# Moving the per-unit weight-remainder subtractions (`wi_rest`, `wo_rest`) of the expert loop from GpSimd to the Vector engine

A Trainium2 kernel in raw Bass, reviewed for correctness before it was run.

## The reference

~~~python
import numpy as np
import jax
import jax.numpy as jnp
def _softmax(x, axis=-1):
    return jax.nn.softmax(x, axis=axis)
def _gelu(x):
    return jax.nn.gelu(x, approximate=True)
def _silu(x):
    return jax.nn.silu(x)
def _sigmoid(x):
    return jax.nn.sigmoid(x)
def _layernorm(x, axis=-1, eps=1e-05):
    m = jnp.mean(x, axis=axis, keepdims=True)
    v = jnp.var(x, axis=axis, keepdims=True)
    return (x - m) / jnp.sqrt(v + eps)
def _scatter_add(tgt, idx, src, axis=0):
    return tgt.at[idx].add(src)
def _segment_sum(src, seg, n):
    return jax.ops.segment_sum(src, seg, n)
kernel_name = 'mk_cond_resid_d2_seqx_r4_dbf965'
def setup_inputs(seed: int=0):
    np.random.seed(seed)
    _w = jnp.asarray
    def _rec_inputs():
        import jax
        import jax.numpy as jnp
        _rk = jax.random.key(seed)
        x = 7.22e-05 + 1 * jax.random.normal(jax.random.fold_in(_rk, 1), (8, 512, 256), jnp.float32)
        _lenS = 512 - jax.random.randint(jax.random.fold_in(_rk, 7), (8,), 0, max(1, 512 // 4) + 1, jnp.int32)
        _lenS2 = 512 - jax.random.randint(jax.random.fold_in(_rk, 8), (8,), 0, max(1, 512 // 4) + 1, jnp.int32)
        condB_tauraws = -5.74692 + 0.777674 * jax.random.normal(jax.random.fold_in(_rk, 11), (8,), jnp.float32)
        cond_256 = -0.000235209 + 0.019331 * jax.random.normal(jax.random.fold_in(_rk, 12), (8, 64), jnp.float32)
        condB_bn2 = jnp.zeros((8,), jnp.float32)
        cond_1024 = -4.10585e-05 + 0.0199478 * jax.random.normal(jax.random.fold_in(_rk, 14), (8, 256), jnp.float32)
        itok_B_0_2 = jax.random.randint(jax.random.fold_in(_rk, 15), (8,), 0, 3, jnp.int32)
        return (x, condB_tauraws, cond_256, condB_bn2, cond_1024, itok_B_0_2)
    x, condB_tauraws, cond_256, condB_bn2, cond_1024, itok_B_0_2 = _rec_inputs()
    def _L0_cond_setup():
        import jax, jax.numpy as jnp
        import numpy as np
        import math
        B, T, E, D = (4, 512, 256, 4)
        def _tau_init(t):
            a = 0.1 ** (1.0 / max(t - 1, 1))
            tt = -math.log(max(a, 1e-10))
            return math.log(math.exp(tt) - 1 + 1e-10)
        def causal_ema(b, tau_raw):
            alpha = jnp.exp(-jax.nn.softplus(tau_raw)).astype(b.dtype)
            def step(h, bt):
                h = alpha * h + bt
                return (h, h)
            h0 = jnp.zeros((b.shape[0], b.shape[2]), b.dtype)
            _, hs = jax.lax.scan(step, h0, jnp.swapaxes(b, 0, 1))
            return jnp.swapaxes(hs, 0, 1)
        key = jax.random.key(seed)
        ks = jax.random.split(key, 10)
        s = 0.02
        return {'x': jax.random.normal(ks[0], (B, T, E), jnp.float32), 'tau_ctx': jnp.float32(_tau_init(max(T // 2, 4))), 'tau_raws': jnp.array([_tau_init(max(T // 2 ** i, 2)) for i in range(D)], jnp.float32), 'Wg': jax.random.normal(ks[1], (E, 2 * E), jnp.float32) * s, 'bg': jnp.full((E,), -0.5, jnp.float32), 'Wn1': jax.random.normal(ks[2], (E // 4, E), jnp.float32) * s, 'bn1': jnp.zeros((E // 4,), jnp.float32), 'Wn2': jax.random.normal(ks[3], (D, E // 4), jnp.float32) * s, 'bn2': jnp.zeros((D,), jnp.float32), 'blend': jax.random.normal(ks[4], (D, E), jnp.float32) * s, 'Wsoma': jax.random.normal(ks[5], (E, E), jnp.float32) * s, 'bsoma': jnp.zeros((E,), jnp.float32), 'Wtemp': jax.random.normal(ks[6], (E, E), jnp.float32) * s, 'btemp': jnp.zeros((E,), jnp.float32), 'Wout': jax.random.normal(ks[7], (E, E), jnp.float32) * s, 'gamma': jnp.ones((E,), jnp.float32), 'beta': jnp.zeros((E,), jnp.float32)}
    _L0_cond_all = _L0_cond_setup()
    _L0_cond_in = {k: v for k, v in _L0_cond_all.items() if k in ('tau_ctx', 'Wg', 'bg', 'Wn1', 'bn1', 'Wsoma', 'bsoma', 'Wtemp', 'btemp', 'Wout', 'gamma', 'beta')}
    del _L0_cond_all
    def _L1_cond_setup():
        import jax, jax.numpy as jnp
        import numpy as np
        B, S, D, F, E = (8, 256, 256, 1024, 4)
        def _dense(x, wi, wo):
            return jax.nn.relu(x @ wi) @ wo
        key = jax.random.key(seed)
        ks = jax.random.split(key, 10)
        scale = 0.02
        return {'hidden_states': jax.random.normal(ks[0], (B, S, D), jnp.float32), 'type_idx': jax.random.randint(ks[1], (B,), 0, 3, jnp.int32), 'expert_wi': jax.random.normal(ks[2], (E, D, F), jnp.float32) * scale, 'expert_wo': jax.random.normal(ks[3], (E, F, D), jnp.float32) * scale, 'share_wi': jax.random.normal(ks[4], (3, D, F), jnp.float32) * scale, 'share_wo': jax.random.normal(ks[5], (3, F, D), jnp.float32) * scale, 'gate_vecs': jnp.array([[0.22, 0.22, 0.2, 0.2], [0.2, 0.22, 0.22, 0.2], [0.2, 0.2, 0.22, 0.22]], jnp.float32), 'gate_w1': jax.random.normal(ks[6], (4 * D, D), jnp.float32) * scale, 'gate_w2': jax.random.normal(ks[7], (D, 4), jnp.float32) * scale}
    _L1_cond_all = _L1_cond_setup()
    _L1_cond_in = {k: v for k, v in _L1_cond_all.items() if k in ('expert_wi', 'expert_wo', 'share_wi', 'share_wo', 'gate_vecs', 'gate_w1', 'gate_w2')}
    del _L1_cond_all
    return {'x': x, 'condB_tauraws': condB_tauraws, 'cond_256': cond_256, 'condB_bn2': condB_bn2, 'cond_1024': cond_1024, 'itok_B_0_2': itok_B_0_2, 'L0_cond_tau_ctx': _L0_cond_in['tau_ctx'], 'L0_cond_Wg': _L0_cond_in['Wg'], 'L0_cond_bg': _L0_cond_in['bg'], 'L0_cond_Wn1': _L0_cond_in['Wn1'], 'L0_cond_bn1': _L0_cond_in['bn1'], 'L0_cond_Wsoma': _L0_cond_in['Wsoma'], 'L0_cond_bsoma': _L0_cond_in['bsoma'], 'L0_cond_Wtemp': _L0_cond_in['Wtemp'], 'L0_cond_btemp': _L0_cond_in['btemp'], 'L0_cond_Wout': _L0_cond_in['Wout'], 'L0_cond_gamma': _L0_cond_in['gamma'], 'L0_cond_beta': _L0_cond_in['beta'], 'L1_cond_expert_wi': _L1_cond_in['expert_wi'], 'L1_cond_expert_wo': _L1_cond_in['expert_wo'], 'L1_cond_share_wi': _L1_cond_in['share_wi'], 'L1_cond_share_wo': _L1_cond_in['share_wo'], 'L1_cond_gate_vecs': _L1_cond_in['gate_vecs'], 'L1_cond_gate_w1': _L1_cond_in['gate_w1'], 'L1_cond_gate_w2': _L1_cond_in['gate_w2']}
def reference(x, condB_tauraws, cond_256, condB_bn2, cond_1024, itok_B_0_2, L0_cond_tau_ctx, L0_cond_Wg, L0_cond_bg, L0_cond_Wn1, L0_cond_bn1, L0_cond_Wsoma, L0_cond_bsoma, L0_cond_Wtemp, L0_cond_btemp, L0_cond_Wout, L0_cond_gamma, L0_cond_beta, L1_cond_expert_wi, L1_cond_expert_wo, L1_cond_share_wi, L1_cond_share_wo, L1_cond_gate_vecs, L1_cond_gate_w1, L1_cond_gate_w2):
    import jax
    import jax.numpy as jnp
    def _L0_cond_ref(x, tau_ctx, tau_raws, Wg, bg, Wn1, bn1, Wn2, bn2, blend, Wsoma, bsoma, Wtemp, btemp, Wout, gamma, beta):
        import jax, jax.numpy as jnp
        import numpy as np
        import math
        B, T, E, D = (4, 512, 256, 4)
        def _tau_init(t):
            a = 0.1 ** (1.0 / max(t - 1, 1))
            tt = -math.log(max(a, 1e-10))
            return math.log(math.exp(tt) - 1 + 1e-10)
        def causal_ema(b, tau_raw):
            alpha = jnp.exp(-jax.nn.softplus(tau_raw)).astype(b.dtype)
            def step(h, bt):
                h = alpha * h + bt
                return (h, h)
            h0 = jnp.zeros((b.shape[0], b.shape[2]), b.dtype)
            _, hs = jax.lax.scan(step, h0, jnp.swapaxes(b, 0, 1))
            return jnp.swapaxes(hs, 0, 1)
        ctx = causal_ema(x, tau_ctx)
        gate_in = jnp.concatenate([x, ctx], axis=-1)
        wg = jax.nn.sigmoid(jnp.einsum('btc,ec->bte', gate_in, Wg) + bg)
        gated = x * wg
        h1 = jax.nn.gelu(jnp.einsum('btc,hc->bth', x, Wn1) + bn1, approximate=False)
        mod = 0.5 + jax.nn.sigmoid(jnp.einsum('bth,dh->btd', h1, Wn2) + bn2)
        traces = jax.vmap(lambda tau, m: causal_ema(gated * m[..., None], tau))(tau_raws, jnp.moveaxis(mod, -1, 0))
        blend_w = jax.nn.softmax(blend, axis=0)
        temporal = jnp.einsum('dbtc,dc->btc', traces, blend_w)
        gate = jax.nn.sigmoid(jnp.einsum('btc,ec->bte', temporal, Wtemp) + btemp)
        soma = jax.nn.gelu(jnp.einsum('btc,ec->bte', x, Wsoma) + bsoma, approximate=False)
        out = jnp.einsum('btc,ec->bte', soma * gate, Wout)
        mu = out.mean(-1, keepdims=True)
        var = out.var(-1, keepdims=True)
        return (out - mu) / jnp.sqrt(var + 1e-05) * gamma + beta
    def _L1_cond_ref(hidden_states, type_idx, expert_wi, expert_wo, share_wi, share_wo, gate_vecs, gate_w1, gate_w2):
        import jax, jax.numpy as jnp
        import numpy as np
        B, S, D, F, E = (8, 256, 256, 1024, 4)
        def _dense(x, wi, wo):
            return jax.nn.relu(x @ wi) @ wo
        s0 = _dense(hidden_states, share_wi[0], share_wo[0])
        s1 = _dense(hidden_states, share_wi[1], share_wo[1])
        s2 = _dense(hidden_states, share_wi[2], share_wo[2])
        idx_a = type_idx
        idx_b = type_idx + 1
        out_a = jnp.einsum('bsf,bfd->bsd', jax.nn.relu(jnp.einsum('bsd,bdf->bsf', hidden_states, expert_wi[idx_a])), expert_wo[idx_a])
        out_b = jnp.einsum('bsf,bfd->bsd', jax.nn.relu(jnp.einsum('bsd,bdf->bsf', hidden_states, expert_wi[idx_b])), expert_wo[idx_b])
        p = jax.nn.softmax(gate_vecs / 0.1, axis=-1)
        wa = p[type_idx, idx_a][:, None, None]
        wb = p[type_idx, idx_b][:, None, None]
        expert_out = out_a * wa + out_b * wb
        gi = jnp.concatenate([expert_out[:, 0], s0[:, 0], s1[:, 0], s2[:, 0]], axis=-1)
        g = jax.nn.softmax(jax.nn.relu(gi @ gate_w1) @ gate_w2, axis=-1)
        out = expert_out * g[:, 0, None, None] + s0 * g[:, 1, None, None] + s1 * g[:, 2, None, None] + s2 * g[:, 3, None, None]
        return out
    x = x + _L0_cond_ref(x, L0_cond_tau_ctx, condB_tauraws, L0_cond_Wg, L0_cond_bg, L0_cond_Wn1, L0_cond_bn1, cond_256, condB_bn2, cond_1024, L0_cond_Wsoma, L0_cond_bsoma, L0_cond_Wtemp, L0_cond_btemp, L0_cond_Wout, L0_cond_gamma, L0_cond_beta)
    x = x + _L1_cond_ref(x, itok_B_0_2, L1_cond_expert_wi, L1_cond_expert_wo, L1_cond_share_wi, L1_cond_share_wo, L1_cond_gate_vecs, L1_cond_gate_w1, L1_cond_gate_w2)
    return x
_drawn_inputs = setup_inputs
def setup_inputs(seed=0):
    import zlib
    import numpy as np
    out = dict(_drawn_inputs(seed))
    spreads = {'condB_bn2': (0.0, 2.0),
     'L0_cond_bg': (-0.5, 0.6),
     'L0_cond_bn1': (0.0, 2.0),
     'L0_cond_bsoma': (0.0, 0.1),
     'L0_cond_btemp': (0.0, 0.336),
     'L0_cond_gamma': (1.0, 0.2),
     'L0_cond_beta': (0.0, 0.1)}
    factors = {'condB_tauraws': 8.0,
     'cond_256': 8.0,
     'cond_1024': 44.502,
     'L0_cond_Wn1': 8.0,
     'L1_cond_expert_wi': 4.935,
     'L1_cond_expert_wo': 4.151,
     'L1_cond_gate_vecs': 40.102,
     'L1_cond_gate_w1': 8.0,
     'L1_cond_gate_w2': 8.0}
    for name, (base, spread) in spreads.items():
        noise = np.random.default_rng([zlib.crc32(name.encode()), seed]).standard_normal(out[name].shape)
        drawn = base * np.exp(spread * noise) if base else spread * noise
        out[name] = jnp.asarray(drawn.astype(out[name].dtype))
    for name, factor in factors.items():
        out[name] = (out[name] * factor).astype(out[name].dtype)
    return out
~~~

## The kernel before

This version passed the check below.

Parts that the change does not touch are left out, as marked.

~~~python
from contextlib import ExitStack
import numpy as np
import concourse.bass as bass
from concourse import mybir
ALU = mybir.AluOpType
ACT = mybir.ActivationFunctionType
F32 = mybir.dt.float32
F32R = mybir.dt.float32r
I32 = mybir.dt.int32
AX_X = mybir.AxisListType.X
P = 128
B, T, E = 8, 512, 256
CT = E // P
D = 8
H1 = P // 2
F = 1024
NE = 4
NS = 3
TYPES = 3
FFNS = NS + 2
UF = F // 2
UT = UF // P
UNITS = FFNS * F // UF
TPF = F // P
SLOTS = FFNS * TPF
LAG = 2
NU = 4
TT = T // P
LN_EPS = 1e-5
W_N1, W_N2, W_GATE, W_SOMA, W_TEMP, W_OUT, W_ALL = np.cumsum(
    [0, CT * P, P, 2 * CT * E, CT * E, CT * E, CT * E]).tolist()
W_PARTS = (slice(0, W_GATE), slice(W_GATE, W_SOMA), slice(W_SOMA, W_ALL))
(C_BG, C_BSOMA, C_BTEMP, C_GAMMA, C_BETA, C_BN1, C_BN2, C_BLEND, C_TAU, C_GV, C_ALL) = np.cumsum(
    [0, CT, CT, CT, CT, CT, 1, 1, CT * D, D + 1, TYPES * NE]).tolist()
PLAN_TENSOR = {
# ... lines 36 to 38 left out
PLAN_SCALAR = {
# ... lines 40 to 43 left out
PLAN_VECTOR = {
# ... lines 45 to 52 left out
PLAN_SYNC = {
    3: ["mod"], 4: ["modb0", "modb1"], 8: ["store"], 10: ["modb2"], 14: ["modb3"], 33: ["next_x"],
}
PLANS = {"sync": PLAN_SYNC, "tensor": PLAN_TENSOR, "scalar": PLAN_SCALAR, "vector": PLAN_VECTOR, "gpsimd": {}}
def from_slot(plan, first, head):
    return {**head, **{k: names for k, names in plan.items() if k >= first}}
FIRST_PLANS = {
# ... lines 60 to 66 left out
FILLERS = {"x": 10, "out": 3, "normed1": 2, "x2": 7, "gate": 5, "mix": 20}
OPEN_SPREAD = 2
OPEN_VECTOR_INPUTS = {0: 0, 1: 1, 4: 3, 6: 5}
GATE_PART_SLOT = 33
MIX_ORDER = (1, 2, 3, 0)
HALF = T // 2
FINAL_OWN = P
AUX_BANKS = {"mod_hidden": (0,), "mod": (1,), "gate_hidden": (0,)}
GATING = {"gate_hidden", "gate_logits", "gate_exp", "gate_part", "gate_soft",
          "mix0", "mix1", "mix2", "mix3", "store"}
def later(count):
    return not isinstance(count, int) or count > 0
def final(f):
    return isinstance(f, int) and f == B - 1
class Period:
    def __init__(self, n, f, n_parity, f_parity, aux_before, plans=PLANS):
# ... lines 83 to 90 left out
    def steps(self, engine, slot):
        for name in self.plans[engine].get(slot, ()):
            if (self.f if name in GATING else self.n) is not None:
                yield name
def build(nc, x, w_ctx, params, types_row, types_all, shared_wi, shared_wo, expert_wi, expert_wo,
          gate_w1, gate_w2, out):
    mod_scratch = nc.dram_tensor("mod_scratch", [D, T], F32, kind="Internal").ap()
    with ExitStack() as ctx:
        def sb(name, shape, dt=F32):
            return ctx.enter_context(nc.sbuf_tensor(name, shape, dt))
        def sem(name):
            return ctx.enter_context(nc.semaphore(name))
        def sems(name, n):
            return [sem(f"{name}{i}") for i in range(n)]
        raw_wi = sb("raw_wi", [P, 2, CT * UF])
        raw_wo = sb("raw_wo", [P, 2, UT * E])
        wi_hi = sb("wi_hi", [P, 2, CT * UF], F32R)
        wi_lo = sb("wi_lo", [P, 2, CT * UF], F32R)
        wo_hi = sb("wo_hi", [P, 2, UT * E], F32R)
        wo_lo = sb("wo_lo", [P, 2, UT * E], F32R)
        hid_hi = sb("hid_hi", [P, NU, T], F32R)
        hid_lo = sb("hid_lo", [P, NU, T], F32R)
# ... lines 113 to 165 left out
        ps_up = [ctx.enter_context(nc.psum_tensor(f"ps_up{i}", [P, T], F32)) for i in range(NU)]
        ps_down = [ctx.enter_context(nc.psum_tensor(f"ps_down{i}", [P, T], F32)) for i in range(CT)]
        ps_aux = [ctx.enter_context(nc.psum_tensor(f"ps_aux{i}", [P, T], F32)) for i in range(2)]
# ... lines 169 to 180 left out
        wo_loaded = sems("wo_loaded", 2)
        wi_hi_ready = sem("wi_hi_ready")
        wo_hi_ready = sem("wo_hi_ready")
        wi_ready = sem("wi_ready")
        wo_ready = sem("wo_ready")
        up_done = sem("up_done")
        hid_hi_ready = sem("hid_hi_ready")
# ... lines 188 to 282 left out
        def y_at(i, parity):
            return 4 if i == 1 and parity else i
        raw_wc = y[:, :, :, :].rearrange("p i c t -> p (i c t)")
        open_modulation = y[:, 1:5, :, :]
# ... lines 287 to 321 left out
        ENGINES = {"sync": nc.sync, "tensor": nc.tensor, "scalar": nc.scalar, "vector": nc.vector,
                   "gpsimd": nc.gpsimd}
        def unit_of(b, u):
            if u >= UNITS:
                b, u = b + 1, u - UNITS
            return b, u, b * UNITS + u, u % 2
        @block.sync
        def _(sp):
            expert = {}
            def load_wi(b, u):
                b, u, count, buf = unit_of(b, u)
                if later(count - 1):
                    sp.wait_ge(wi_ready, count - 1)
                sp.dma_start(raw_wi[:, buf, :], source(shared_wi, expert_wi, b, u)).then_inc(wi_loaded[buf], 16)
            def load_wo(b, u):
                b, u, count, buf = unit_of(b, u)
                if later(count - 1):
                    sp.wait_ge(wo_ready, count - 1)
                sp.dma_start(raw_wo[:, buf, :], source(shared_wo, expert_wo, b, u)).then_inc(wo_loaded[buf], 16)
            def source(shared, experts, b, u):
                ffn, half = u // 2, u % 2
                if ffn < NS:
                    return shared[ffn, half]
                if (ffn, half) == (NS, 0) and shared is shared_wi:
                    at = b if isinstance(b, int) else bass.ds(b, 1)
                    cell = types_sb[0:1, b:b + 1] if isinstance(b, int) else types_sb[0:1, at]
# ... lines 348 to 355 left out
            def mixture(b, k, parity, last):
                m = k // 4
                if k % 4 == 0 and not (last and m + 3 >= UNITS):
                    load_wi(b, m + 3)
                if k % 4 == 1 and not (last and m + 3 >= UNITS):
                    load_wo(b, m + 3)
            def beside(step, k, p):
# ... lines 363 to 368 left out
                elif step.startswith("modb"):
# ... lines 370 to 374 left out
                    sp.dma_start(modb[:, q % 2, :, :], mod_scratch[2 * q:2 * q + 2, :].partition_broadcast(P))\
                        .then_inc(modb_loaded[q % 2], 16)
                elif step == "store" and final(f):
                    for c in range(CT):
                        sp.wait_ge(mixed, f * 8 + 7 + c)
# ... lines 380 to 413 left out
            for _ in drive("sync", mixture, beside):
                pass
            sp.wait_ge(out_stored, (B - 1) * 16)
            for c in range(CT):
                sp.wait_ge(last_stored[c], 16)
        @block.tensor
        def _(pe):
# ... lines 421 to 424 left out
            def up(b, k, parity, tokens=slice(0, T), done=True):
                u, j = k // UT, k % UT
                if k == 0 and tokens.stop == T:
                    pe.wait_ge(x2_split, b + 1)
                if j == 0:
                    pe.wait_ge(wi_ready, b * UNITS + (u + 1))
                ps = ps_up[k % NU][:, tokens]
                for c in range(CT):
                    at = slice(c * UF + j * P, c * UF + (j + 1) * P)
                    mm = product(ps, wi_hi[:, u % 2, at], wi_lo[:, u % 2, at], x2_hi[:, parity, c, tokens],
                                 x2_lo[:, parity, c, tokens], c == 0, c == CT - 1)
                if done:
                    mm.then_inc(up_done, 1)
            def down(b, k):
                u, j = k // UT, k % UT
                ffn = k // TPF
                if j == 0:
                    pe.wait_ge(wo_ready, b * UNITS + (u + 1))
                pe.wait_ge(hid_ready, b * SLOTS + (k + 1))
                for c in range(CT):
                    at = slice(j * E + c * P, j * E + (c + 1) * P)
                    if k % TPF == 0 and ffn == 0 and later(b * 2):
                        pe.wait_ge(experts_ready, b * 2 - (1 - c))
                    if k % TPF == 0 and ffn > 0:
                        pe.wait_ge(y_ready, b * 8 + (2 * ffn - 1 + c))
                    mm = product(ps_down[c][:, :], wo_hi[:, u % 2, at], wo_lo[:, u % 2, at], hid_hi[:, k % NU, :],
                                 hid_lo[:, k % NU, :], k % TPF == 0, k % TPF == TPF - 1)
                mm.then_inc(down_done, 1)
            def mixture(b, k, parity, last):
                if isinstance(b, int) and b == 0 and k == 0:
                    pe.wait_ge(open_modh, 2)
                    pe.wait_ge(open_soma1, CT)
                if k + LAG < SLOTS:
                    up(b, k + LAG, parity)
                elif not last:
                    up(b + 1, k + LAG - SLOTS, 1 - parity)
                down(b, k)
# ... lines 462 to 616 left out
            for _ in way:
                pass
            fill("mix", ps_aux[1])
            pe.wait_ge(experts_ready, B * 2)
# ... lines 621 to 626 left out
        def _(act):
# ... lines 628 to 631 left out
            def wi_round(b, u):
                b, u, count, buf = unit_of(b, u)
                act.wait_ge(wi_loaded[buf], b * (UNITS // 2 * 16) + 16 * (u // 2 + 1))
                if later(count * UT - UT):
                    act.wait_ge(up_done, count * UT - UT)
                hi(wi_hi[:, buf, :], raw_wi[:, buf, :]).then_inc(wi_hi_ready, 1)
            def wo_round(b, u):
                b, u, count, buf = unit_of(b, u)
                act.wait_ge(wo_loaded[buf], b * (UNITS // 2 * 16) + 16 * (u // 2 + 1))
                if later(count * UT - UT):
                    act.wait_ge(down_done, count * UT - UT)
                hi(wo_hi[:, buf, :], raw_wo[:, buf, :]).then_inc(wo_hi_ready, 1)
            def relu(b, k):
                act.wait_ge(up_done, b * SLOTS + (k + 1))
# ... lines 646 to 658 left out
            def mixture(b, k, parity, last):
                if k % TPF == 0 and k > 0:
                    read_out(b, k // TPF - 1, parity)
                if k + LAG < SLOTS:
                    relu(b, k + LAG)
                elif not last:
                    relu(b + 1, k + LAG - SLOTS)
                m = k // 4
                if k % 4 == 0 and not (last and m + 1 >= UNITS):
                    wo_round(b, m + 1)
                if k % 4 == 2 and not (last and m + 2 >= UNITS):
                    wi_round(b, m + 2)
            def beside(step, k, p):
# ... lines 672 to 752 left out
                act.activation(mod[:, :], ps_up[1][0:D, :], ACT.Sigmoid, bias=par[0:D, C_BN2:C_BN2 + 1])\
                    .then_inc(open_modded, 1)
                act.wait_ge(open_modded, 1)
                act.activation(mod[:, :], mod[:, :], ACT.Copy, bias=0.5).then_inc(mod_ready, 1)
                for c in range(CT):
                    act.wait_ge(open_wgate, c + 1)
                    act.activation(gates[:, c, :], ps_aux[c][:, :], ACT.Sigmoid, bias=col(C_BG, c)).then_inc(open_wsig, 1)
                act.wait_ge(blend_ready, CT)
                act.wait_ge(ident_loaded, 16)
                for d in range(D - 1):
                    for c in range(CT):
                        at = d * CT + c
                        act.activation(diag[:, at * P:(at + 1) * P], ident[:, :], ACT.Copy, scale=blend_w[:, c, d:d + 1])\
                            .then_inc(open_diag, 1)
                for c in range(CT):
                    act.wait_ge(open_soma, c + 1)
                    act.activation(soma[:, c, :], ps_up[2 + c][:, :], ACT.Gelu, bias=col(C_BSOMA, c))
                act.wait_ge(warm, 2)
                fetch_table(ACT.Sigmoid)
                wi_round(0, 0)
                act.wait_ge(open_x1, 16)
                hi(both(x2_hi[:, 1, :, :]), both(y[:, 1, :, :])).then_inc(open_x1_hi, 1)
                wo_round(0, 0)
                wi_round(0, 1)
                for c in range(CT):
                    act.wait_ge(open_temp, c + 1)
                    hi(ct_hi[:, c, :], open_traces[(D - 1) % len(open_traces)][:, c, :]).then_inc(open_temp_hi, 1)
                for c in range(CT):
                    act.activation(x2[:, 0, c, :], xt[:, c, :], ACT.Identity, bias=col(C_BETA, c)).then_inc(open_base, 1)
                for c in range(CT):
                    act.wait_ge(open_tgate, c + 1)
                    for h in range(2):
                        act.activation(gates[:, c, half(h)], ps_aux[c][:, half(h)], ACT.Sigmoid, bias=col(C_BTEMP, c))\
                            .then_inc(open_tsig, 1)
                    for h in range(2):
                        act.wait_ge(open_sg, 2 * c + h + 1)
                        hi(xg_hi[:, c, half(h)], gates[:, c, half(h)]).then_inc(open_sg_hi, 1)
                act.wait_ge(warm, 3)
                fetch_table(ACT.Sqrt)
                def x2_round(h):
                    act.wait_ge(x2_ready, h + 1)
                    hi(x2_hi[:, 0, :, half(h)], x2[:, 0, :, half(h)]).then_inc(open_x2_hi, 1)
                for h in range(2):
                    act.wait_ge(open_meanvar, h + 1)
                    act.activation(std[:, 2 * h:2 * h + 2], meanvar[:, 2 * h:2 * h + 2, 1], ACT.Sqrt, bias=eps[:, :])\
                        .then_inc(open_std, 1)
                act.wait_ge(warm, 4)
                fetch_table(ACT.Gelu)
                x2_round(0)
                x2_round(1)
                act.wait_ge(open_x1_done, 3)
                act.activation(modh[:, :], ps_down[1][:, :], ACT.Gelu, bias=col(C_BN1)).then_inc(open_modh, 1)
                act.wait_ge(open_modh, 2)
                hi(modh_hi[:, :], modh[:, :]).then_inc(modh_hi_ready, 1)
                for c in range(CT):
                    act.activation(soma[:, c, :], ps_aux[c][:, :], ACT.Gelu, bias=col(C_BSOMA, c)).then_inc(open_soma1, 1)
            opening()
            relu(0, 0)
            relu(0, 1)
            for _ in drive("scalar", mixture, beside):
                pass
            act.wait_ge(gate_soft, B * 6)
            for i in MIX_ORDER:
                act.activation(final_gates[:, i * P:(i + 1) * P], ident[:, :], ACT.Copy, scale=g[:, i:i + 1])\
                    .then_inc(final_diag, 1)
        @block.vector
        def _(dve):
            def lo(out_ap, in_ap, hi_ap):
                return dve.tensor_tensor(out_ap, in_ap, f32(hi_ap), ALU.subtract)
            def both(t):
                return t[:, :, :].rearrange("p c t -> p (c t)")
            def relu_lo(b, k):
                dve.wait_ge(hid_hi_ready, b * SLOTS + (k + 1))
                dve.scalar_tensor_tensor(hid_lo[:, k % NU, :], ps_up[k % NU][:, :], 0.0, f32(hid_hi[:, k % NU, :]),
                                         ALU.max, ALU.subtract).then_inc(hid_ready, 1)
            def add_expert_b(b, tokens, done, tiles=range(CT)):
                dve.wait_ge(down_done, b * SLOTS + SLOTS)
                dve.wait_ge(y_ready, b * 8 + 8)
                for c in tiles:
                    dve.scalar_tensor_tensor(y[:, 0, c, tokens], ps_down[c][:, tokens], wa_now[:, 1:2], y[:, 0, c, tokens],
                                             ALU.mult, ALU.add).then_inc(done, 1)
            def pick_weights(b):
                if later(b * 2):
                    dve.wait_ge(experts_ready, b * 2)
                source = wab[:, :, b] if isinstance(b, int) else wab[:, :, bass.ds(b, 1)].rearrange("p a o -> p (a o)")
                dve.tensor_copy(wa_now[:, :], source).then_inc(wa_ready, 1)
            def shared_gate_part(b, parity):
                dve.wait_ge(y_ready, b * 8 + 6)
                for i, q in enumerate((2, 3, 4, 5, 6, 7)):
                    first = y[:, y_at(q // 2, parity), q % 2, 0:1]
                    if i == 0:
                        last = dve.tensor_scalar(gpart[:, :], gw1[:, q, :], first, None, ALU.mult)
                    else:
                        dve.wait_ge(gate_part, b * 8 + i)
                        last = dve.scalar_tensor_tensor(gpart[:, :], gw1[:, q, :], first, gpart[:, :], ALU.mult, ALU.add)
                    last.then_inc(gate_part, 1)
            def mixture(b, k, parity, last):
                if k == 0 and not (isinstance(b, int) and b == 0):
                    add_expert_b(b - 1, slice(0, T), experts_ready)
                if k + LAG < SLOTS:
                    relu_lo(b, k + LAG)
                elif not last:
                    relu_lo(b + 1, k + LAG - SLOTS)
                if k == 0:
                    pick_weights(b)
                if k == GATE_PART_SLOT:
                    shared_gate_part(b, parity)
            def mix(f, parity, i):
                at = MIX_ORDER.index(i)
                if at == 0:
                    dve.wait_ge(gate_soft, f * 6 + 6)
                for c in range(CT):
                    if at:
                        dve.wait_ge(mixed, f * 8 + (2 * at - 1 + c))
                    dve.scalar_tensor_tensor(x2[:, parity, c, :], y[:, y_at(i, parity), c, :], g[:, i:i + 1], x2[:, parity, c, :],
                                             ALU.mult, ALU.add).then_inc(mixed, 1)
            def final_mix(parity):
                dve.wait_ge(gate_soft, (B - 1) * 6 + 6)
                dve.wait_ge(experts_ready, B * 2)
                for at, i in enumerate(MIX_ORDER):
                    for c, tokens in ((0, slice(0, T)), (1, slice(0, FINAL_OWN))):
                        if at:
                            dve.wait_ge(mixed, (B - 1) * 8 + (2 * at - 1 + c))
                        dve.scalar_tensor_tensor(x2[:, parity, c, tokens], y[:, y_at(i, parity), c, tokens], g[:, i:i + 1],
                                                 x2[:, parity, c, tokens], ALU.mult, ALU.add).then_inc(mixed, 1)
                dve.wait_ge(final_sum, 1)
                dve.tensor_tensor(x2[:, parity, 1, FINAL_OWN:T], ps_aux[1][:, FINAL_OWN:T], x2[:, parity, 1, FINAL_OWN:T],
                                  ALU.add).then_inc(final_added, 1)
            def beside(step, k, p):
                n, f = p.n, p.f
                if step in ("x_lo", "next_x_lo"):
                    m = n + (step == "next_x_lo")
                    dve.wait_ge(x_hi_ready, m + 1)
                    lo(both(xg_lo), both(xt), both(xg_hi)).then_inc(x_ready, 1)
                elif step in ("ctx_scan", "next_ctx_scan"):
                    m = n + (step == "next_ctx_scan")
                    dve.wait_ge(x_loaded, m * 16 + 16)
                    for c in range(CT):
                        dve.tensor_tensor_scan(ctxt[:, c, :], alpha[:, D:D + 1].broadcast_to([P, T]), xt[:, c, :], 0.0,
                                               ALU.mult, ALU.add).then_inc(ctx_ready, 1)
                elif step in ("ctx_lo", "next_ctx_lo"):
                    m = n + (step == "next_ctx_lo")
                    dve.wait_ge(ctx_hi_ready, m + 1)
                    lo(both(ct_lo), both(ctxt), both(ct_hi)).then_inc(ctx_split, 1)
                elif step == "mod_hidden_lo":
                    dve.wait_ge(modh_hi_ready, n + 1)
                    lo(modh_lo[:, :], modh[:, :], modh_hi[:, :]).then_inc(modh_split, 1)
                elif step == "gated":
                    for c in range(CT):
                        dve.wait_ge(aux_free[c], p.aux[c]["wgate"] + 1)
                        dve.tensor_tensor(gates[:, c, :], gates[:, c, :], xt[:, c, :], ALU.mult).then_inc(gated_ready, 1)
                elif step.startswith("ema_in"):
                    d = int(step[-1])
                    if d == 0:
                        dve.wait_ge(gated_ready, n * 2 + 2)
                    if d % 2 == 0:
                        dve.wait_ge(modb_loaded[d // 2 % 2], (n - 1) * 32 + 16 * (d // 4 + 1))
                    for c in range(CT):
                        if d:
                            dve.wait_ge(ema_sum, (n - 1) * (2 * D) + (2 * d - 1 + c))
                        dve.scalar_tensor_tensor(trace[:, c, :], modb[:, d // 2 % 2, d % 2, :], 0.5, gates[:, c, :],
                                                 ALU.add, ALU.mult).then_inc(ema_in, 1)
                    dve.wait_ge(ema_in, (n - 1) * (2 * D) + (2 * d + 1))
                    dve.tensor_tensor_scan(trace[:, 0, :], alpha[:, d:d + 1].broadcast_to([P, T]), trace[:, 0, :], 0.0,
                                           ALU.mult, ALU.add).then_inc(ema_trace, 1)
                elif step.startswith("ema_out"):
                    d = int(step[-1])
                    dve.wait_ge(ema_in, (n - 1) * (2 * D) + (2 * d + 2))
                    dve.tensor_tensor_scan(trace[:, 1, :], alpha[:, d:d + 1].broadcast_to([P, T]), trace[:, 1, :], 0.0,
                                           ALU.mult, ALU.add).then_inc(ema_trace, 1)
                    for c in range(CT):
                        dve.wait_ge(ema_trace, (n - 1) * (2 * D) + (2 * d + 1 + c))
                        if d == 0:
                            last = dve.tensor_scalar(temporal[:, c, :], trace[:, c, :], blend_w[:, c, 0:1], None, ALU.mult)
                        else:
                            last = dve.scalar_tensor_tensor(temporal[:, c, :], trace[:, c, :], blend_w[:, c, d:d + 1],
                                                            temporal[:, c, :], ALU.mult, ALU.add)
                        last.then_inc(ema_sum, 1)
                elif step == "temp_lo":
                    dve.wait_ge(temp_hi_ready, n)
                    lo(both(ct_lo), both(temporal), both(ct_hi)).then_inc(temp_split, 1)
                elif step == "sg":
                    for c in range(CT):
                        dve.wait_ge(aux_free[c], p.aux[c]["tgate"] + 1)
                        dve.tensor_tensor(gates[:, c, :], gates[:, c, :], soma[:, c, :], ALU.mult).then_inc(sg_ready, 1)
                elif step == "sg_lo":
                    dve.wait_ge(sg_hi_ready, n)
                    lo(both(xg_lo), both(gates), both(xg_hi)).then_inc(sg_split, 1)
                elif step == "ln_stats":
                    for t in range(TT):
# ... lines 943 to 965 left out
                elif step == "x2_lo":
                    dve.wait_ge(x2_hi_ready, n)
                    lo(both(x2_lo[:, p.n_parity, :, :]), both(x2[:, p.n_parity, :, :]),
                       both(x2_hi[:, p.n_parity, :, :])).then_inc(x2_split, 1)
                elif step == "gate_part":
# ... lines 971 to 1072 left out
            def open_scan(d):
                of_pool = d not in OPEN_VECTOR_INPUTS
                before = sum((e in OPEN_VECTOR_INPUTS) != of_pool for e in range(d))
                buf = open_traces[d % len(open_traces)]
                for c in range(CT):
                    if of_pool:
                        dve.wait_ge(open_in_pool, before * CT + c + 1)
                    else:
                        dve.wait_ge(open_in_dve, before * CT + c + 1)
                    dve.tensor_tensor_scan(buf[:, c, :], alpha[:, d:d + 1].broadcast_to([P, T]), buf[:, c, :], 0.0,
                                           ALU.mult, ALU.add).then_inc(open_trace, 1)
            def open_norm_in(h):
# ... lines 1085 to 1108 left out
            def open_x2_lo(h):
                dve.wait_ge(open_x2_hi, h + 1)
                return lo(x2_lo[:, 0, :, half(h)], x2[:, 0, :, half(h)], x2_hi[:, 0, :, half(h)])
            def opening():
                maxima_and_decays()
# ... lines 1114 to 1117 left out
                dve.wait_ge(x_hi_ready, 1)
                lo(both(xg_lo), both(xt), both(xg_hi)).then_inc(x_ready, 1)
                dve.wait_ge(wc_hi_ready, 1)
                lo(wc_lo[:, 0:W_N2], raw_wc[:, 0:W_N2], wc_hi[:, 0:W_N2])
                at = slice(W_N2, W_N2 + P)
                lo(wc_hi[H1:P, at], raw_wc[H1:P, at], wc_hi[H1:P, at]).then_inc(wc_ready[0], 1)
                dve.wait_ge(wc_hi_ready, 2)
                lo(wc_lo[:, W_PARTS[1]], raw_wc[:, W_PARTS[1]], wc_hi[:, W_PARTS[1]]).then_inc(wc_ready[1], 1)
                dve.wait_ge(wc_loaded[2], 16)
                dve.tensor_copy(wc_hi[:, W_PARTS[2]], raw_wc[:, W_PARTS[2]]).then_inc(wc_hi_last, 1)
                dve.wait_ge(ctx_hi_ready, 1)
                lo(both(ct_lo), both(ctxt), both(ct_hi)).then_inc(ctx_split, 1)
                dve.wait_ge(ident_loaded, 16)
                for d in range(OPEN_SPREAD):
                    dve.tensor_scalar(select[:, d, :], ones[0:D, :], ident[0:D, d:d + 1], None, ALU.mult)\
                        .then_inc(open_select, 1)
                dve.wait_ge(modh_hi_ready, 1)
                lo(modh_lo[:, :], modh[:, :], modh_hi[:, :]).then_inc(modh_split, 1)
                blend_weights()
                expert_weights()
                for c in range(CT):
                    dve.wait_ge(open_wsig, c + 1)
                    dve.tensor_tensor(gates[:, c, :], gates[:, c, :], xt[:, c, :], ALU.mult).then_inc(gated_ready, 1)
                dve.wait_ge(gated_ready, CT)
                for d in range(D):
                    for e, place in OPEN_VECTOR_INPUTS.items():
                        if place == d:
                            open_input(e)
                    open_scan(d)
                total = open_traces[(D - 1) % len(open_traces)]
                for c in range(CT):
                    dve.wait_ge(open_trace, (D - 1) * CT + c + 1)
                    dve.wait_ge(open_sum, (D - 2) * CT + c + 1)
                    dve.wait_ge(blend_ready, CT)
                    dve.scalar_tensor_tensor(total[:, c, :], total[:, c, :], blend_w[:, c, D - 1:D], ps_down[c][:, :],
                                             ALU.mult, ALU.add).then_inc(open_temp, 1)
                for c in range(CT):
                    dve.wait_ge(open_temp_hi, c + 1)
                    lo(ct_lo[:, c, :], total[:, c, :], ct_hi[:, c, :]).then_inc(open_temp_split, 1)
                for c in range(CT):
                    for h in range(2):
                        dve.wait_ge(open_tsig, 2 * c + h + 1)
                        dve.tensor_tensor(gates[:, c, half(h)], gates[:, c, half(h)], soma[:, c, half(h)], ALU.mult)\
                            .then_inc(open_sg, 1)
                    for h in range(2):
                        dve.wait_ge(open_sg_hi, 2 * c + h + 1)
                        lo(xg_lo[:, c, half(h)], gates[:, c, half(h)], xg_hi[:, c, half(h)]).then_inc(open_sg_split, 1)
                open_norm_in(0)
                open_norm_out(0)
                open_norm_in(1)
                open_norm_out(1)
                open_residual(0)
                open_residual(1)
                open_x2_lo(0).then_inc(open_x2_split, 1)
                open_x2_lo(1).then_inc(x2_split, 1)
                dve.wait_ge(gw1_loaded, 16)
                dve.wait_ge(gw2_loaded, 16)
            opening()
            relu_lo(0, 0)
            relu_lo(0, 1)
            way = drive("vector", mixture, beside)
            next(way)
            add_expert_b(B - 1, slice(0, 1), first_token)
            for _ in way:
                pass
        @block.gpsimd
        def _(pool):
            def wi_rest(b, u):
                b, u, count, buf = unit_of(b, u)
                pool.wait_ge(wi_hi_ready, count + 1)
                pool.tensor_tensor(wi_lo[:, buf, :], raw_wi[:, buf, :], f32(wi_hi[:, buf, :]), ALU.subtract)\
                    .then_inc(wi_ready, 1)
            def wo_rest(b, u):
                b, u, count, buf = unit_of(b, u)
                pool.wait_ge(wo_hi_ready, count + 1)
                pool.tensor_tensor(wo_lo[:, buf, :], raw_wo[:, buf, :], f32(wo_hi[:, buf, :]), ALU.subtract)\
                    .then_inc(wo_ready, 1)
            def mixture(b, k, parity, last):
                m = k // 4
                if k % 4 == 0 and not (last and m + 1 >= UNITS):
                    wo_rest(b, m + 1)
                if k % 4 == 2 and not (last and m + 2 >= UNITS):
                    wi_rest(b, m + 2)
            def open_input(d):
                if d >= len(open_traces):
                    pool.wait_ge(open_sum, (d - len(open_traces) + 1) * CT)
                pool.wait_ge(open_modb[d // 2], 16)
                for c in range(CT):
                    pool.tensor_tensor(open_traces[d % len(open_traces)][:, c, :], open_modulation[:, d // 2, d % 2, :],
                                       gates[:, c, :], ALU.mult).then_inc(open_in_pool, 1)
            def opening():
                pool.wait_ge(wc_hi_last, 1)
                pool.tensor_tensor(wc_lo[:, W_PARTS[2]], raw_wc[:, W_PARTS[2]], f32(wc_hi[:, W_PARTS[2]]), ALU.subtract)\
                    .then_inc(wc_ready[2], 1)
                pool.wait_ge(gated_ready, CT)
                for d in range(D):
                    if d not in OPEN_VECTOR_INPUTS:
                        open_input(d)
                wi_rest(0, 0)
                pool.wait_ge(open_x1_hi, 1)
                pool.tensor_tensor(x2_lo[:, 1, :, :], y[:, 1, :, :], f32(x2_hi[:, 1, :, :]), ALU.subtract)\
                    .then_inc(open_x1_split, 1)
                wo_rest(0, 0)
                wi_rest(0, 1)
            opening()
            for _ in drive("gpsimd", mixture, None):
                pass
def kernel(**inputs):
    import concourse.bacc as bacc
    from concourse.bass_utils import run_bass_kernel_spmd
    a = {k: np.asarray(v) for k, v in inputs.items()}
    def rows(w):
        k, n = w.shape[0] // P, w.shape[1]
        return w.reshape(k, P, n).transpose(1, 0, 2).reshape(P, k * n)
    def cols(v):
        return v.reshape(-1, P).T
    def padded(w, r, c):
        out = np.zeros((r, c), np.float32)
        out[:w.shape[0], :w.shape[1]] = w
        return out
    def every(v):
        return np.tile(v.reshape(1, -1), (P, 1))
    w_ctx = np.concatenate([
        rows(np.tile(a["L0_cond_Wn1"].T, (1, 2))), padded(np.tile(a["cond_256"].T, (2, 1)), P, P), rows(a["L0_cond_Wg"].T),
        rows(a["L0_cond_Wsoma"].T), rows(a["L0_cond_Wtemp"].T), rows(a["L0_cond_Wout"].T)], axis=1)
    params = np.concatenate([
        cols(a["L0_cond_bg"]), cols(a["L0_cond_bsoma"]), cols(a["L0_cond_btemp"]), cols(a["L0_cond_gamma"]),
        cols(a["L0_cond_beta"]), np.tile(a["L0_cond_bn1"][:, None], (2, 1)), padded(a["condB_bn2"][:, None], P, 1),
        a["cond_1024"].reshape(D, CT, P).transpose(2, 1, 0).reshape(P, CT * D),
        every(np.concatenate([a["condB_tauraws"], a["L0_cond_tau_ctx"].reshape(1)])),
        every(a["L1_cond_gate_vecs"])], axis=1)
    def wi_units(w):
        return w.reshape(-1, CT, P, 2, UF).transpose(0, 3, 2, 1, 4).reshape(-1, 2, P, CT * UF)
    def wo_units(w):
        return w.reshape(-1, 2, UT, P, E).transpose(0, 1, 3, 2, 4).reshape(-1, 2, P, UT * E)
    sent = {
        "x": np.concatenate([a["x"].reshape(B, T, CT, P).transpose(0, 3, 2, 1).reshape(B, P, CT * T),
                             np.zeros((1, P, CT * T), np.float32)]),
        "w_ctx": np.stack([w_ctx, padded(np.eye(P, dtype=np.float32), P, w_ctx.shape[1])]),
        "params": params,
        "types_row": a["itok_B_0_2"].reshape(1, B),
        "types_all": every(a["itok_B_0_2"]),
        "shared_wi": wi_units(a["L1_cond_share_wi"]),
        "shared_wo": wo_units(a["L1_cond_share_wo"]),
        "expert_wi": wi_units(a["L1_cond_expert_wi"]),
        "expert_wo": wo_units(a["L1_cond_expert_wo"]),
        "gate_w1": rows(a["L1_cond_gate_w1"]),
        "gate_w2": every(a["L1_cond_gate_w2"].T),
    }
    nc = bacc.Bacc("TRN2", target_bir_lowering=False, num_devices=1)
    arrays, args = {}, []
    for name, v in sent.items():
        v = np.ascontiguousarray(v)
        arrays[f"in_{name}"] = v
        args.append(nc.dram_tensor(f"in_{name}", v.shape, mybir.dt.from_np(v.dtype), kind="ExternalInput").ap())
    args.append(nc.dram_tensor("out_t", (B, P, CT * T), F32, kind="ExternalOutput").ap())
    build(nc, *args)
    r = run_bass_kernel_spmd(nc, [arrays], core_ids=[0])
# ... lines 1276 to 1278 left out
~~~

## The change

Each feed-forward weight unit is split into a rounded part on ScalarE (`wi_hi`, `wo_hi`) and a remainder, `wi_lo` and `wo_lo`, found by subtraction. The change lets VectorE compute the remainders during the mixture slots with its existing `lo` helper, since VectorE is about twice as fast as GpSimd on a two-input elementwise op. GpSimd keeps the opening's remainders (`wi_rest(0, 0)`, `wo_rest(0, 0)`, `wi_rest(0, 1)`), where VectorE is busy with scans. The slots, the semaphores and the counts stay as they were.

~~~diff
--- before.py
+++ after.py
@@ -824,8 +824,16 @@
             def relu_lo(b, k):
                 dve.wait_ge(hid_hi_ready, b * SLOTS + (k + 1))
                 dve.scalar_tensor_tensor(hid_lo[:, k % NU, :], ps_up[k % NU][:, :], 0.0, f32(hid_hi[:, k % NU, :]),
                                          ALU.max, ALU.subtract).then_inc(hid_ready, 1)
+            def wi_rest(b, u):
+                b, u, count, buf = unit_of(b, u)
+                dve.wait_ge(wi_hi_ready, count + 1)
+                lo(wi_lo[:, buf, :], raw_wi[:, buf, :], wi_hi[:, buf, :]).then_inc(wi_ready, 1)
+            def wo_rest(b, u):
+                b, u, count, buf = unit_of(b, u)
+                dve.wait_ge(wo_hi_ready, count + 1)
+                lo(wo_lo[:, buf, :], raw_wo[:, buf, :], wo_hi[:, buf, :]).then_inc(wo_ready, 1)
             def add_expert_b(b, tokens, done, tiles=range(CT)):
                 dve.wait_ge(down_done, b * SLOTS + SLOTS)
                 dve.wait_ge(y_ready, b * 8 + 8)
                 for c in tiles:
@@ -852,8 +860,13 @@
                 if k + LAG < SLOTS:
                     relu_lo(b, k + LAG)
                 elif not last:
                     relu_lo(b + 1, k + LAG - SLOTS)
+                m = k // 4
+                if k % 4 == 0 and not (last and m + 1 >= UNITS):
+                    wo_rest(b, m + 1)
+                if k % 4 == 2 and not (last and m + 2 >= UNITS):
+                    wi_rest(b, m + 2)
                 if k == 0:
                     pick_weights(b)
                 if k == GATE_PART_SLOT:
                     shared_gate_part(b, parity)
@@ -1192,13 +1205,9 @@
                 pool.wait_ge(wo_hi_ready, count + 1)
                 pool.tensor_tensor(wo_lo[:, buf, :], raw_wo[:, buf, :], f32(wo_hi[:, buf, :]), ALU.subtract)\
                     .then_inc(wo_ready, 1)
             def mixture(b, k, parity, last):
-                m = k // 4
-                if k % 4 == 0 and not (last and m + 1 >= UNITS):
-                    wo_rest(b, m + 1)
-                if k % 4 == 2 and not (last and m + 2 >= UNITS):
-                    wi_rest(b, m + 2)
+                pass
             def open_input(d):
                 if d >= len(open_traces):
                     pool.wait_ge(open_sum, (d - len(open_traces) + 1) * CT)
                 pool.wait_ge(open_modb[d // 2], 16)
~~~

## The check

The check is the build for the chip, then a run in the instruction-level simulator with its race detector on. The run must end, and the outputs must be finite and agree with the reference within bounds. The ways it can end:

A. it passes
B. a data race: two accesses to the same memory (SBUF, PSUM or DRAM) that nothing orders, a PSUM bank conflict among them
C. a semaphore race: a wait that different increments can meet, or an increment or clear that is not ordered with a wait and can change what the wait sees
D. deadlock or hang: instructions wait on each other for ever, whether the build finds the cycle, the simulator stops, or the run times out
E. NaN or inf turns up in an output or on the way
F. wrong values: finite, but they differ from the reference by more than the check allows
G. a read of memory that was never written or still holds another tile's data, or an access out of bounds
H. the build refuses the kernel: no space, an operand or instruction that the hardware rules do not allow, or a check of the builder such as low-precision accumulation
I. the chip stops the program with an error

## The review, before the run

**Semaphores with two producers.** This is the main risk. `wi_ready` and `wo_ready` had one incrementing engine, GpSimd, so the n-th increment always meant unit n. Now GpSimd supplies the opening's increments and VectorE the rest. The first hand-over on each semaphore must be ordered.

*`wi_ready`.* GpSimd supplies increments 1 and 2.
- VectorE's first is `wi_rest(0, 2)` at k = 2, after `relu_lo(0, 4)` in the same slot.
- That waits `hid_hi_ready` ≥ 5, so `up_done` ≥ 5, so `up(0, 4)` has run.
- `up(0, 4)` waited `wi_ready` ≥ 2, which only GpSimd can meet by then. The hand-over is ordered.

*`wo_ready`.* GpSimd supplies increment 1, `wo_rest(0, 0)`. VectorE's first is `wo_rest(0, 1)` at k = 0. What precedes it:
- `relu_lo(0, 2)` needs `up(0, 2)`, which needs only `wi_ready` ≥ 1. GpSimd posts that before `wo_rest(0, 0)`.
- `pe.wait_ge(open_modh, 2)` leads back to GpSimd's x1 split, which is also before `wo_rest(0, 0)`.
- `wo_hi_ready` ≥ 2 comes from `wo_round(0, 1)`. Its guard is `count * UT - UT` = 4 − 4 = 0, so it makes no `down_done` wait. It needs only `wo_loaded[1]`.
- PE's own wait for `wo_ready` ≥ 1 is in `down(0, 0)`, after `up(0, 2)`, so it does not gate VectorE.

No visible chain runs from GpSimd's `wo_rest(0, 0)` to VectorE's `wo_rest(0, 1)`. Two waits for the value 1 can therefore be met by either increment:
- `down(0, 0)` could read `wo_lo[:, 0]` before GpSimd has written it.
- `load_wo(0, 2)`, which the mixture's `m + 3` implies is issued in the opening, waits `wo_ready` ≥ `count - 1` = 1. It could refill `raw_wo[:, 0]` while GpSimd still reads it.

GpSimd probably finishes first in time, but no semaphore says so. In the opening the code otherwise keeps engines apart: `open_in_pool` and `open_in_dve`, `wc_hi_ready` and `wc_hi_last`, `wc_ready[2]`.

One escape remains. VectorE ends its opening on `gw1_loaded` and `gw2_loaded`. If the sync queue issues either load after `load_wo(0, 2)`, that gives the missing order. Those lines are not shown, and a load parked behind that wait seems less likely.

**Later counts.** `load_wo(0, 3)` needs 2, which takes both producers. All later increments come from VectorE in program order. Safe.

**Buffer reuse.**
- `wo_lo`: VectorE waits `wo_hi_ready` ≥ count + 1. ScalarE posted that after `down_done` ≥ `count * UT - UT`, so PE has finished unit count − 2. Safe.
- `wi_lo`: the same argument through `up_done`. Safe.
- `raw_wi`, `raw_wo`: after the hand-over, reloads wait for the remainder's own increment. Safe.

**Deadlock.**
- VectorE's new waits come after `relu_lo` in the slot, which already waits for ScalarE's `relu` in that slot. ScalarE's round follows that `relu` directly.
- At k = 4m, `wo_round(m + 1)` needs `down_done` ≥ 4m, that is, slot k − 1.
- At k = 4m + 2, `wi_round(m + 2)` needs `up_done` ≥ k + 2, while `relu(k + 2)` already needed k + 3.
- The loads are issued six or seven slots earlier, and PE needs each remainder four slots later. No cycle found.

**Tail and counts.** The `last` guards match ScalarE's, and `unit_of` carries units into the next batch as before.

**Build and numerics.**
- `lo` already writes F32R tiles from the same operand kinds on VectorE, and both inputs start at partition 0.
- The arithmetic is unchanged.
- GpSimd's `drive` now runs an empty mixture, a small build risk if it emits a hardware loop.

**Least trusted place:** `wo_rest(b, m + 1)` at b = 0, k = 0 on VectorE, against GpSimd's opening `wo_rest(0, 0)`.

A 18%, B 4%, C 70%, D 4%, E 0.5%, F 1%, G 0.5%, H 1.5%, I 0.5%

Forecast: C

## The result

The version failed with a semaphore race.

~~~text
SemaphoreRace: DVE (I-5215) increments semaphore 122:wo_ready from 1 to 2 and is not ordered after SP (I-81)'s wait for it >= 1, which can be met by Pool (I-6898) (incremented it to 1) and also by this update: on hardware the wait may pass after either.
~~~

## The repair

A later version passed the same check. Against the failing version:

~~~diff
--- before.py
+++ after.py
@@ -1169,71 +1169,61 @@
                     lo(ct_lo[:, c, :], total[:, c, :], ct_hi[:, c, :]).then_inc(open_temp_split, 1)
                 for c in range(CT):
                     for h in range(2):
                         dve.wait_ge(open_tsig, 2 * c + h + 1)
                         dve.tensor_tensor(gates[:, c, half(h)], gates[:, c, half(h)], soma[:, c, half(h)], ALU.mult)\
                             .then_inc(open_sg, 1)
                     for h in range(2):
                         dve.wait_ge(open_sg_hi, 2 * c + h + 1)
                         lo(xg_lo[:, c, half(h)], gates[:, c, half(h)], xg_hi[:, c, half(h)]).then_inc(open_sg_split, 1)
+                wi_rest(0, 0)
                 open_norm_in(0)
                 open_norm_out(0)
                 open_norm_in(1)
                 open_norm_out(1)
                 open_residual(0)
                 open_residual(1)
                 open_x2_lo(0).then_inc(open_x2_split, 1)
                 open_x2_lo(1).then_inc(x2_split, 1)
+                wo_rest(0, 0)
+                wi_rest(0, 1)
                 dve.wait_ge(gw1_loaded, 16)
                 dve.wait_ge(gw2_loaded, 16)
             opening()
             relu_lo(0, 0)
             relu_lo(0, 1)
             way = drive("vector", mixture, beside)
             next(way)
             add_expert_b(B - 1, slice(0, 1), first_token)
             for _ in way:
                 pass
         @block.gpsimd
         def _(pool):
-            def wi_rest(b, u):
-                b, u, count, buf = unit_of(b, u)
-                pool.wait_ge(wi_hi_ready, count + 1)
-                pool.tensor_tensor(wi_lo[:, buf, :], raw_wi[:, buf, :], f32(wi_hi[:, buf, :]), ALU.subtract)\
-                    .then_inc(wi_ready, 1)
-            def wo_rest(b, u):
-                b, u, count, buf = unit_of(b, u)
-                pool.wait_ge(wo_hi_ready, count + 1)
-                pool.tensor_tensor(wo_lo[:, buf, :], raw_wo[:, buf, :], f32(wo_hi[:, buf, :]), ALU.subtract)\
-                    .then_inc(wo_ready, 1)
             def mixture(b, k, parity, last):
                 pass
             def open_input(d):
                 if d >= len(open_traces):
                     pool.wait_ge(open_sum, (d - len(open_traces) + 1) * CT)
                 pool.wait_ge(open_modb[d // 2], 16)
                 for c in range(CT):
                     pool.tensor_tensor(open_traces[d % len(open_traces)][:, c, :], open_modulation[:, d // 2, d % 2, :],
                                        gates[:, c, :], ALU.mult).then_inc(open_in_pool, 1)
             def opening():
                 pool.wait_ge(wc_hi_last, 1)
                 pool.tensor_tensor(wc_lo[:, W_PARTS[2]], raw_wc[:, W_PARTS[2]], f32(wc_hi[:, W_PARTS[2]]), ALU.subtract)\
                     .then_inc(wc_ready[2], 1)
                 pool.wait_ge(gated_ready, CT)
                 for d in range(D):
                     if d not in OPEN_VECTOR_INPUTS:
                         open_input(d)
-                wi_rest(0, 0)
                 pool.wait_ge(open_x1_hi, 1)
                 pool.tensor_tensor(x2_lo[:, 1, :, :], y[:, 1, :, :], f32(x2_hi[:, 1, :, :]), ALU.subtract)\
                     .then_inc(open_x1_split, 1)
-                wo_rest(0, 0)
-                wi_rest(0, 1)
             opening()
             for _ in drive("gpsimd", mixture, None):
                 pass
 def kernel(**inputs):
     import concourse.bacc as bacc
     from concourse.bass_utils import run_bass_kernel_spmd
     a = {k: np.asarray(v) for k, v in inputs.items()}
     def rows(w):
         k, n = w.shape[0] // P, w.shape[1]
~~~

## Which parts matter

Each of these was run through the same check:

- the repair without its part at lines 1198 to 1207 (from `def wi_rest(b, u):`) of the failing version: passed the check
- only the part of the repair at lines 1178 to 1178 (from `open_norm_in(0)`) of the failing version: failed with a data race ("RaceCondition: Single-core race (core 0) / READ(raw_wi) without proper synchronization with prior op WRITE(raw_wi) that updates wi_loaded0 to 32, but this READ only waited on wi_loaded0 >= 16. The prior op is SDMA packets on HWDGE queue of SP (qSPDynamicHW) engines 0,1,2,3,4,5,6,7,8,9,10,11,12,13,14,15 (#19 on engine 0). / Prior Instruction I-79 :  SP DMACopy wait:S[wi_ready]>=1 out=[dt.float32@raw_wi_set:[[2048, 128], [1, 1024]]] in=[dt.float32@in_shared_wi_set+262144:[[1024, 128], [1, 1024]]] queue=qSPDynamicHW mode=Copy oob_is_err=True cce_op=AluOpTyp")
- only the part of the repair at lines 1186 to 1186 (from `dve.wait_ge(gw1_loaded, 16)`) of the failing version: failed with a data race ("RaceCondition: Single-core race (core 0) / READ(raw_wo) without proper synchronization with prior op WRITE(raw_wo) that updates wo_loaded0 to 32, but this READ only waited on wo_loaded0 >= 16. The prior op is SDMA packets on HWDGE queue of SP (qSPDynamicHW) engines 0,1,2,3,4,5,6,7,8,9,10,11,12,13,14,15 (#20 on engine 0). / Prior Instruction I-81 :  SP DMACopy wait:S[wo_ready]>=1 out=[dt.float32@raw_wo_set:[[2048, 128], [1, 1024]]] in=[dt.float32@in_shared_wo_set+262144:[[1024, 128], [1, 1024]]] queue=qSPDynamicHW mode=Copy oob_is_err=True cce_op=AluOpTyp")
- only the part of the repair at lines 1225 to 1225 (from `wi_rest(0, 0)`) of the failing version: read memory that it had not written, or went out of bounds ("RuntimeError: Attempt to read data for sbuf tensor wi_lo (id: 9) accessed memory that's uninitialized")
- only the part of the repair at lines 1229 to 1230 (from `wo_rest(0, 0)`) of the failing version: read memory that it had not written, or went out of bounds ("RuntimeError: Attempt to read data for sbuf tensor wo_lo (id: 11) accessed memory that's uninitialized")
- the repair without its part at lines 1178 to 1178 (from `open_norm_in(0)`) of the failing version: read memory that it had not written, or went out of bounds ("RuntimeError: Attempt to read data for sbuf tensor wi_lo (id: 9) accessed memory that's uninitialized")

## Why

**The fault.** After the change, two engines increment `wo_ready` for the first two units.
- GpSimd's opening still runs `wo_rest(0, 0)`, its only increment of `wo_ready`.
- VectorE's mixture now runs `wo_rest(b, m + 1)` at `k % 4 == 0`. Its first increment is therefore `wo_rest(0, 1)` at k = 0.

Every waiter reads the count as "units 0 to n − 1 are done". That holds only if the increments arrive in unit order, and nothing orders these two:
- VectorE's `wo_rest(0, 1)` waits `wo_hi_ready` ≥ 2, which ScalarE posts from `wo_round(0, 1)`. The guard there, `later(count * UT - UT)`, is later(0), so it makes no `down_done` wait.
- `relu_lo(0, 2)`, earlier in the same slot, needs `up(0, 2)`. Of `wi_ready` and `wo_ready`, PE has by then waited only for `wi_ready` ≥ 1, in `up(0, 0)`, and GpSimd posts that before `wo_rest(0, 0)`.

**The message.** I-81 is `load_wo(0, 2)`. A part run prints it as a copy into `raw_wo` from offset 262144 of the shared weights. One FFN is 2 × 128 × 1024 = 262144 elements, so this is `shared[1, 0]`, unit 2. Its wait is `count - 1` = 1. GpSimd brought the count to 1 and VectorE then raised it to 2. Had VectorE come first, its increment would have met the same wait. The load could then overwrite `raw_wo[:, 0]` while GpSimd still reads it. `down(0, 0)` waits for the same value 1 and could read `wo_lo[:, 0]` too early.

**Evidence from a part run.** Removing GpSimd's `wo_rest(0, 0)` and `wi_rest(0, 1)` (lines 1229 to 1230) alone gives an uninitialised read of `wo_lo`. In that run VectorE is the only shown source of `wo_ready`, and PE, the only shown reader of `wo_lo`, must have passed its wait to read it. So VectorE's increment does not depend on GpSimd's `wo_rest(0, 0)`. The `gw1_loaded` and `gw2_loaded` waits supply no such order either.

**The repair.** It moves all three opening remainders to VectorE and deletes them from GpSimd. Both semaphores then have one incrementer, working in unit order, so the value 1 again means unit 0. This is a cure, because the missing order now comes from VectorE's program order.

Each addition needs its matching deletion:
- An addition alone counts a unit twice. Both such runs (1178 and 1186) fail with a data race in which a reload waiting for 1 is not ordered with another read of the raw buffer.
- A deletion alone leaves a unit unwritten. Lines 1225, lines 1229 to 1230, and the whole repair without 1178 all end in uninitialised reads.

Deleting the GpSimd definitions (lines 1198 to 1207) does nothing for the fault: the repair passes without it.

**Not settled.**
- Whether the two `wi_rest` calls had to move. The message names only `wo_ready`, and the `wi_ready` hand-over looks ordered through `up(0, 4)`, which waits `wi_ready` ≥ 2.
- Whether moving `wo_rest(0, 0)` alone would pass. Not run.
- Whether GpSimd would ever really be late. In the simulated run it was first.

## On a chip

It could do harm: if VectorE's increment landed first, the reload could change `raw_wo` under GpSimd's subtraction, or PE could read `wo_lo` before it is written, giving wrong values. The Trainium skill's architecture overview says the engines run in parallel and synchronise only through semaphores, so coming first in the simulated run is no guarantee. That the bad order really occurs on a chip is not shown.

## The review in hindsight

The review was right, and it named the semaphore, both producers and the waiter that the tool reported. The deciding step was to treat the hand-over of each semaphore separately. For `wi_ready` it found a chain through `up(0, 4)`. For `wo_ready` it wrote "No visible chain runs from GpSimd's `wo_rest(0, 0)` to VectorE's `wo_rest(0, 1)`". That rested in part on two checkable numbers: the guard `count * UT - UT` = 0 in `wo_round(0, 1)`, and `up(0, 2)` needing only `wi_ready` ≥ 1.

It inferred from `m + 3` that `load_wo(0, 2)` is issued in the opening and waits for 1. The printed form of I-81 bears out the unit and the wait.

It left one escape open, an order through `gw1_loaded` or `gw2_loaded`, because the lines that issue those loads are left out. The part run without GpSimd's `wo_rest(0, 0)` closes it: VectorE still got past those waits. No real flaw shows in the argument.

## What to carry to other kernels

When work that increments a counting semaphore moves to another engine, check whether every increment moved, the opening's or prologue's included. If two engines now share the count, look at the first increment of the new engine and find the chain of waits that puts it after the old engine's last one. Do this for each semaphore on its own: here the same move looked ordered on `wi_ready` and raced on `wo_ready`. Move the call and delete the old one together, since the part runs show a double count racing and a missing one reading unwritten memory.
